# A change to a kernel

A Trainium2 kernel in raw Bass. Each change is traced through the code before it is run; then its result is given, and at the end why.

## The inputs

From the reference program:

~~~python
kernel_name = 'mk_perceiver_d2_seqx_r2_3ed189'
~~~

The reference program's inputs, by name, type and shape:

~~~text
x: float32 [8, 64, 512]
ctx_768: float32 [8, 1601, 384]
mask_BxS2_bk0: bool [8, 1601]
mask_BxS_bf1: bool [8, 64]
mask_BxS2_bf1: bool [8, 1601]
L0_xattn_ln_x_g: float32 [384]
L0_xattn_ln_x_b: float32 [384]
L0_xattn_ln_l_g: float32 [512]
L0_xattn_ln_l_b: float32 [512]
L0_xattn_qn_g: float32 [64]
L0_xattn_kn_g: float32 [64]
L0_xattn_Wq: float32 [512, 512]
L0_xattn_Wkv: float32 [1024, 384]
L0_xattn_Wlkv: float32 [1024, 512]
L0_xattn_Wo: float32 [512, 512]
L0_xattn_bo: float32 [512]
L0_attn_qkv_w: float32 [512, 1536]
L0_attn_qkv_b: float32 [1536]
L0_attn_out_w: float32 [512, 512]
L0_attn_out_b: float32 [512]
L0_ffn_Wg_s: float32 [1024, 512]
L0_ffn_Wu_s: float32 [1024, 512]
L0_ffn_Wd_s: float32 [512, 1024]
L0_ffn_Wg: float32 [8, 1024, 512]
L0_ffn_Wu: float32 [8, 1024, 512]
L0_ffn_Wd: float32 [8, 512, 1024]
L0_ffn_Wr: float32 [8, 512]
L0_ffn_rb: float32 [8]
L1_xattn_Wq: float32 [512, 128]
L1_xattn_Wk: float32 [384, 128]
L1_xattn_Wv: float32 [384, 512]
L1_xattn_W_film_in: float32 [512, 1024]
L1_xattn_b_film_in: float32 [1024]
L1_xattn_W_film_out: float32 [512, 1024]
L1_xattn_b_film_out: float32 [1024]
L1_xattn_g_norm_in: float32 [512]
L1_xattn_b_norm_in: float32 [512]
L1_xattn_g_norm_out: float32 [512]
L1_xattn_b_norm_out: float32 [512]
L1_xattn_g_ffn: float32 [512]
L1_xattn_b_ffn: float32 [512]
L1_xattn_W1: float32 [512, 2048]
L1_xattn_b1: float32 [2048]
L1_xattn_W2: float32 [2048, 512]
L1_xattn_b2: float32 [512]
L1_xattn_log_dt: float32 [512]
L1_xattn_A_re: float32 [512, 64]
L1_xattn_A_im: float32 [512, 64]
L1_xattn_C_re: float32 [512, 64]
L1_xattn_C_im: float32 [512, 64]
L1_xattn_D_skip: float32 [512]
L1_xattn_mod_gate: float32 []
L1_attn_wq: float32 [512, 512]
L1_attn_wk: float32 [512, 32]
L1_attn_wv: float32 [512, 32]
L1_attn_wo: float32 [512, 512]
L1_ffn_Wr: float32 [512, 8]
L1_ffn_W1: float32 [8, 512, 2048]
L1_ffn_W2: float32 [8, 2048, 512]
~~~

## The kernel

This version passes the check below. Parts that the changes do not touch are left out, as marked.

~~~python
from contextlib import ExitStack
import numpy as np
import concourse.bass as bass
from concourse import mybir
ALU = mybir.AluOpType
ACT = mybir.ActivationFunctionType
AXX = mybir.AxisListType.X
F32 = mybir.dt.float32
F32R = mybir.dt.float32r
BF16 = mybir.dt.bfloat16
U8 = mybir.dt.uint8
P = 128
NB, SEQ, D = 8, 64, 512
TOK = NB * SEQ
NT = TOK // P
KD = D // P
CTX, DC = 1601, 384
KC = DC // P
# ... lines 19 to 23 left out
MASKED = -1e30
FIRST = 1
class Steps:
    def __init__(self, eng, sem, base=0):
        self.eng, self.sem, self.n, self.base = eng, sem, 0, base
# ... lines 29 to 35 left out
def rows(vec, n=None):
    return vec.partition_broadcast(P)
class Core:
    def __init__(self, nc, ctx, dram, out, debug):
        self.nc, self.dram, self.out, self.debug = nc, dram, out, debug
        self.ident = ctx.enter_context(nc.sbuf_tensor("ident", [P, P], F32))
        self.eps = ctx.enter_context(nc.sbuf_tensor("eps", [P, 1], F32))
        self.zero = ctx.enter_context(nc.sbuf_tensor("zero", [P, 1, 1], F32))
        self.kern = ctx.enter_context(nc.sbuf_tensor("kern", [P, KD, SEQ], F32))
        self.x = ctx.enter_context(nc.sbuf_tensor("x", [P, NT, D], F32))
        self.hT = ctx.enter_context(nc.sbuf_tensor("hT", [P, KD, TOK], F32))
        self.hn = ctx.enter_context(nc.sbuf_tensor("hn", [P, NT, D], F32))
def tokens(dram3):
    return dram3.rearrange("b s d -> (b s) d").rearrange("(t p) d -> p t d", p=P)
class Stage:
    def __init__(self, nc, name):
        self.nc, self.name, self.ctx, self.sems = nc, name, ExitStack(), []
# ... lines 53 to 60 left out
    def sb(self, name, shape, dt=F32):
        return self.ctx.enter_context(self.nc.sbuf_tensor(f"{self.name}_{name}", shape, dt))
    def ps(self, name, shape, dt=F32):
        return self.ctx.enter_context(self.nc.psum_tensor(f"{self.name}_{name}", shape, dt))
    def sem(self, name):
        self.sems.append(self.nc.alloc_semaphore(f"{self.name}_{name}"))
        return self.sems[-1]
# ... lines 68 to 70 left out
    pe.matmul(out, left[0], right[0], start=(k == 0), stop=False)
    pe.matmul(out, left[0], right[1], start=False, stop=False)
    return pe.matmul(out, left[1], right[0], start=False, stop=(k == last_k))
# ... lines 74 to 77 left out
    def __init__(self, s, n=NT, name="norm"):
        self.n = n
        self.stats = s.sb(f"{name}_stats", [P, n, 6])
        self.mv = s.sb(f"{name}_mv", [P, n, 2])
        self.rstd = s.sb(f"{name}_rstd", [P, n])
        self.measured, self.rooted = s.sem(f"{name}_measured"), s.sem(f"{name}_rooted")
        self.normed = s.sem(f"{name}_normed")
        self.own, self.inverted = s.sem(f"{name}_own"), s.sem(f"{name}_inverted")
    def on_vector(self, dve, src, dst, turn=0):
# ... lines 87 to 108 left out
def transpose_tokens(pe, turned_psum, src, ident, ready, filled, drained=None, n=NT):
# ... lines 110 to 116 left out
def xattn0(g):
    nc, d = g.nc, g.dram
    PAIRS, SLOTS, HALVES = 4, CT + 1, 2
    PER_HALF = SLOTS // HALVES
    WIDE = PER_HALF * P
# ... lines 122 to 134 left out
    with Stage(nc, "a") as s:
        q_T = s.sb("q_T", [P, 4, TOK])
        kl_T = s.sb("kl_T", [P, 4, TOK])
        norm = Norm(s)
# ... lines 139 to 151 left out
        bias = s.sb("bias", [P, KC])
        swap = s.sb("swap", [P, P])
        both = s.sb("both", [P, P])
        mask8 = s.sb("mask8", [P, 2, WIDE], U8)
        mask = s.sb("mask", [P, WIDE], BF16)
# ... lines 157 to 164 left out
        keys = s.sb("keys", [P, 4, D])
# ... lines 166 to 170 left out
        top = s.sb("top", [P, 2, 2])
        shared_top = s.sb("shared_top", [P, 2, 2])
        total = s.sb("total", [P, 2, 2])
        share = s.sb("share", [P, 2 * PAIRS])
# ... lines 175 to 179 left out
        wq, wlk = probs_T[:, 4:8, :], probs_T[:, 8:12, :]
# ... lines 181 to 192 left out
        sc = [s.ps(f"sc{i}", [P, 2, D]) for i in range(2)]
# ... lines 194 to 196 left out
        wk_in, small_in = s.sem("wk_in"), s.sem("small_in")
        chunk_in = [s.sem(f"chunk_in{i}") for i in range(AHEAD)]
        context_in = [[s.sem(f"context_in{i}_{n}") for n in range(NG)] for i in range(2)]
        mask_in = [s.sem(f"mask_in{i}") for i in range(2)]
        dve_own, pool_own = s.sem("dve_own"), s.sem("pool_own")
# ... lines 202 to 208 left out
        turned_keys, keys_out = s.sem("turned_keys"), s.sem("keys_out")
        mask_ready, latents_ready = s.sem("mask_ready"), s.sem("latents_ready")
        scores_full, scores_out = s.sem("scores_full"), s.sem("scores_out")
        swapped, shared, exped = s.sem("swapped"), s.sem("shared"), s.sem("exped")
# ... lines 213 to 223 left out
        q_full, q_out, qk_made = s.sem("q_full"), s.sem("q_out"), s.sem("qk_made")
# ... lines 225 to 409 left out
            def invert(n):
                dve.wait_ge(totalled, n + 1)
                col = share[:, n % (2 * PAIRS):n % (2 * PAIRS) + 1]
                own.did(dve.reciprocal(col[0:SEQ, :], side[0:SEQ, DC + 2:DC + 3]))
                own.did(dve.reciprocal(latent_share[SEQ:P, :], side[SEQ:P, DC + 2:DC + 3]))
                own.did(dve.reciprocal(col[SEQ:P, :], side[SEQ:P, DC + 3:DC + 4]))
                own.wait()
                for h, scale in ((0, latent_share[SEQ:P, :]), (1, col[SEQ:P, :])):
                    latents = probs[SEQ:P, n % 2 * 2 + h, 6 * P:6 * P + SEQ]
                    dve.tensor_scalar(latents, latents, scale, None, ALU.mult).then_inc(latents_scaled, 1)
# ... lines 420 to 511 left out
            def put_keys(b, t):
                n, m = CT * b + t, size(t)
                act.wait_ge(turned_keys, n + 1)
                act.activation(k_T[:, :, t * P:t * P + m], turned[t % 2][:, :, 0:m], ACT.Copy).then_inc(keys_out, 1)
# ... lines 516 to 526 left out
            def put_mix(n):
                act.wait_ge(mix_full, n + 1)
                act.wait_ge(latents_scaled, 2 * n + 2)
                if n >= 2:
                    act.wait_ge(back_full, n - 1)
                act.activation(mixed[:, n % 2, :], mix[:, 0:DC], ACT.Copy,
                               scale=share[:, n % (2 * PAIRS):n % (2 * PAIRS) + 1]).then_inc(mix_out, 1)
# ... lines 534 to 651 left out
        def _(pe):
# ... lines 653 to 686 left out
            def scores(b, p):
# ... lines 688 to 931 left out
def causal_attention(g, name, w_dram, n_k, rope, v_dram, v_cols, wo_dram, bias_dram, scale):
    nc, d = g.nc, g.dram
    H, HD = 16, 32
    NQK = 4 + n_k
    NPROJ = NQK * (2 if rope else 1)
    with Stage(nc, name) as s:
# ... lines 938 to 940 left out
        norm = Norm(s)
# ... lines 942 to 946 left out
        scores = s.sb("scores", [P, 2, H, SEQ])
        top = s.sb("top", [P, 2, H])
        total = s.sb("total", [P, 2, H])
        probs_T = s.sb("probs_T", [P, 2, 8, P])
        o_T = s.sb("o_T", [P, 4, TOK])
        if rope:
            half = s.sb("half", [P, TOK])
            cos = s.sb("cos", [P, TOK])
            sin = s.sb("sin", [P, TOK])
        else:
            bias = s.sb("bias", [P, NQK])
# ... lines 958 to 961 left out
        qk_in, v_in, o_in, side_in = s.sem("qk_in"), s.sem("v_in"), s.sem("o_in"), s.sem("side_in")
# ... lines 963 to 966 left out
        scores_full, masked, centred = s.sem("scores_full"), s.sem("masked"), s.sem("centred")
        exped, probs_ready, probs_turned = s.sem("exped"), s.sem("probs_ready"), s.sem("probs_turned")
# ... lines 969 to 1007 left out
        def _(dve):
# ... lines 1009 to 1031 left out
            for t in range(NT):
                u = R_V + t
                dve.wait_ge(ring_full, u + 1)
                part = flat(ring[u % 4])[:, 0:v_cols]
# ... lines 1036 to 1076 left out
        def _(act):
# ... lines 1078 to 1083 left out
            def exponentiate(t):
                act.wait_ge(centred, t + 1)
                act.activation(scores[:, t % 2, :, :], scores[:, t % 2, :, :], ACT.Exp,
                               scale=scale).then_inc(exped, 1)
# ... lines 1088 to 1183 left out
TOP = 2
# ... lines 1185 to 1202 left out
def shared_and_routed_experts(g):
    nc, d = g.nc, g.dram
    F = 1024
# ... lines 1206 to 1224 left out
        for part in range(2):
# ... lines 1226 to 1250 left out
    with Stage(nc, "c") as s:
# ... lines 1252 to 1254 left out
        bias = s.sb("bias", [P, E_N])
        before = s.sb("before", [P, E_N * E_N])
        table = s.sb("table", [P, 2 * E_N + OVER * E_N])
        norm = Norm(s)
# ... lines 1259 to 1264 left out
        ones = s.sb("ones", [P, P])
# ... lines 1266 to 1275 left out
        share = s.sb("share", [P, TOP, NT])
# ... lines 1277 to 1292 left out
        routed, biased, probs_ready = s.sem("routed"), s.sem("biased"), s.sem("probs_ready")
# ... lines 1294 to 1304 left out
        def load_wide(sp, i, e):
            part = wide_source[i][1]
            sp.dma_start(w_wide[:, i % WIDE_RING], d["L0_ffn_W"][bass.ds(e, 1), part]
                         .rearrange("a p k n -> (a p) k n")).then_inc(wide_in[i % WIDE_RING], 16)
        def load_down(sp, i, e):
            part = down_source[i][1]
# ... lines 1311 to 1382 left out
        def _(dve):
# ... lines 1384 to 1389 left out
            def make_slots():
                dve.wait_ge(counted, 1)
                total = y[1][:, NT * E_N:2 * NT * E_N].rearrange("p (t e) -> p t e", t=NT)
# ... lines 1393 to 1613 left out
def capacity_experts(g):
    nc, d = g.nc, g.dram
    F = 2048
    FC = F // P
# ... lines 1618 to 1623 left out
    CHUNKS = 3
    assert 0 < REST <= 32 and 3 * CAP <= 512 < 4 * CAP
    W1_READ, W2_READ = (3, len(TRIPLES)), (len(TRIPLES) + 1, N_RING)
    with Stage(nc, "f") as s:
# ... lines 1628 to 1630 left out
        before = s.sb("before", [P, E_N * E_N])
# ... lines 1632 to 1634 left out
        norm = Norm(s)
# ... lines 1636 to 1668 left out
        pool_own, dve_own = s.sem("pool_own"), s.sem("dve_own")
        turned_full, turned_out, routed, centred = (s.sem("turned_full"), s.sem("turned_out"), s.sem("routed"),
                                                    s.sem("centred"))
        exped, gates_ready, rows_full, rows_out = (s.sem("exped"), s.sem("gates_ready"), s.sem("rows_full"),
# ... lines 1673 to 1716 left out
        def _(pool):
# ... lines 1718 to 1721 left out
            pool.affine_select(out=earlier[:], in_=earlier[:], compare_op=ALU.is_gt, fill=0.0, base=0,
                               pattern=[[P, NT], [-1, TOK]], channel_multiplier=1).then_inc(pool_own, 1)
# ... lines 1724 to 1745 left out
        def _(dve):
# ... lines 1747 to 1749 left out
            dve.wait_ge(pool_own, 3)
# ... lines 1751 to 1754 left out
            dve.tensor_tensor(probs[:], logits, stat[:].unsqueeze(2).to_broadcast([P, NT, E_N]),
                              ALU.subtract).then_inc(centred, 1)
            dve.wait_ge(exped, 1)
# ... lines 1758 to 1765 left out
            def place_tokens(e):
# ... lines 1767 to 1770 left out
                for t in range(NT):
                    mine = gate[:, t, e:e + 1]
                    own.did(dve.tensor_scalar(compared[:], row, mine, 0.0, ALU.is_gt, ALU.add,
                                              accum_out=better[:, t:t + 1]))
                    own.wait()
                    own.did(dve.scalar_tensor_tensor(out=compared[:], in0=row, scalar=mine, in1=earlier[:, t, :],
                                                     op0=ALU.is_equal, op1=ALU.mult,
                                                     accum_out=level[:, t:t + 1]))
# ... lines 1779 to 1835 left out
        def _(act):
            act.dma_start(numbers[:], d["token_numbers"]).then_inc(r_in, 16)
            norm.on_scalar(act, g.eps[:])
            for t in range(NT):
                act.wait_ge(turned_full, t + 1)
                act.activation(g.hT[:, :, t * P:(t + 1) * P], acc[t][:].rearrange("p (k n) -> p k n", k=KD),
                               ACT.Copy).then_inc(turned_out, 1)
            act.wait_ge(centred, 1)
            act.activation(probs[:], probs[:], ACT.Exp).then_inc(exped, 1)
            act.wait_ge(r_in, 80)
            act.activation(gate[:, :, E_N], numbers[:], ACT.Copy).then_inc(numbered, 1)
            act.wait_ge(pool_own, 1)
            act.dma_start(g.y_dram[0:1, :], zero[:]).then_inc(zero_stored, 16)
            for e in range(E_N):
                act.wait_ge(rows_full, e + 1)
                act.activation(gate_rows[:, e, :], acc[e % NT][:], ACT.Copy).then_inc(rows_out, 1)
# ... lines 1852 to 1857 left out
            def put_y_T(e, j):
# ... lines 1859 to 1863 left out
                act.activation(y_T[:, lo:hi, :], ring[use % 3][:, 0:(hi - lo) * CAP]
                               .rearrange("p (m n) -> p m n", m=hi - lo), ACT.Copy).then_inc(ring_out, 1)
# ... lines 1866 to 1889 left out
        def _(pe):
            pe.wait_ge(norm.normed, NT)
# ... lines 1892 to 1931 left out
            def wide(e, n):
# ... lines 1933 to 1938 left out
                for m in range(lo, hi):
                    chunk, at = divmod(m * P, F // 2)
                    i = 2 * e + chunk
                    if m in (0, FC // 2):
                        pe.wait_ge(w1_in[i % CHUNKS], 16 * (i // CHUNKS + 1))
# ... lines 1944 to 1948 left out
            def down(e, j):
# ... lines 1950 to 1952 left out
                for m in range(lo, hi):
                    chunk, at = divmod(m * P, D // 2)
                    i = 2 * e + chunk
                    if m in (0, KD // 2):
                        pe.wait_ge(w2_in[i % CHUNKS], 16 * (i // CHUNKS + 1))
# ... lines 1958 to 1992 left out
class StateSpace:
    SMALL = ("ar", "ai", "er", "rs", "rc", "wr", "wi", "nr", "ni", "t0", "t1", "t2")
    STEP = 8
    def __init__(self, s, g):
        self.g, self.s = g, s
        n = [P, KD, S4]
        self.inp = {k: s.sb(f"ss_{k}", n) for k in ("A_re", "A_im", "C_re", "C_im")}
        self.dt = s.sb("ss_dt", [P, KD])
        self.skip = s.sb("ss_skip", [P, KD])
        self.v = {k: s.sb(f"ss_{k}", n) for k in self.SMALL}
        self.fine = s.sb("ss_fine", [P, self.STEP, 2, S4])
        self.coarse = s.sb("ss_coarse", [P, self.STEP, 2, S4])
        self.tmp = s.sb("ss_tmp", [P, SEQ // 2, 2 * S4])
        self.loaded, self.own = s.sem("ss_loaded"), s.sem("ss_own")
        self.dt_ready, self.phased, self.waved, self.dt_used = (s.sem("ss_dt_ready"), s.sem("ss_phased"),
                                                                s.sem("ss_waved"), s.sem("ss_dt_used"))
        self.inverse_in, self.inverse_out = s.sem("ss_inverse_in"), s.sem("ss_inverse_out")
    def on_sync(self, sp):
        d = self.g.dram
        for k, t in self.inp.items():
            sp.dma_start(t[:], d[f"L1_xattn_{k}"]).then_inc(self.loaded, 16)
        sp.dma_start(self.dt[:], d["L1_xattn_log_dt"]).then_inc(self.loaded, 16)
        sp.dma_start(self.skip[:], d["L1_xattn_D_skip"]).then_inc(self.loaded, 16)
    def steps_on_scalar(self, act):
        act.wait_ge(self.loaded, 96)
        act.activation(self.dt[:], self.dt[:], ACT.Exp).then_inc(self.dt_ready, 1)
    def waves_on_scalar(self, act):
        v = self.v
        act.wait_ge(self.phased, 1)
        act.activation(v["er"][:], v["ar"][:], ACT.Exp).then_inc(self.waved, 1)
        act.activation(v["rs"][:], v["rs"][:], ACT.Sin).then_inc(self.waved, 1)
        act.activation(v["rc"][:], v["rc"][:], ACT.Sin).then_inc(self.waved, 1)
    def on_vector(self, dve):
        dve.wait_ge(self.inverse_in, 1)
        dve.reciprocal(self.v["t2"][:], self.v["t2"][:]).then_inc(self.inverse_out, 1)
    def on_gpsimd(self, pool):
# ... lines 2029 to 2041 left out
        for out, shift in (("rs", 0.0), ("rc", 0.25)):
            ts(a["t0"], a["ai"], 1 / (2 * np.pi), shift, ALU.mult, ALU.add)
            ts(a["t0"], a["t0"], MAGIC, -MAGIC, ALU.add, ALU.add)
            src = a["ai"]
            for part in TWO_PI:
                ts(a["t1"], a["t0"], -part, 0.0, ALU.mult, ALU.add)
                tt(a[out], src, a["t1"], ALU.add)
                src = a[out]
# ... lines 2050 to 2073 left out
        tt(a["rs"], a["t0"], a["t1"], ALU.subtract)
# ... lines 2075 to 2078 left out
        def grow(x, h, wr, wi, negated):
            br, bi = wr.to_broadcast([P, h, S4]), wi.to_broadcast([P, h, S4])
# ... lines 2081 to 2083 left out
            tt(yr, yr, t, ALU.add if negated else ALU.subtract)
            tt(yi, xi, br, ALU.mult)
            tt(t, xr, bi, ALU.mult)
            tt(yi, yi, t, ALU.subtract if negated else ALU.add)
        def square(c, wr, wi):
# ... lines 2089 to 2093 left out
            tt(wr, t0, t1, ALU.subtract)
# ... lines 2095 to 2098 left out
        for c in range(KD):
# ... lines 2100 to 2109 left out
            half = self.STEP // 2
            for j in range(2):
                shape = [P, half, self.STEP, 2 * S4]
                terms = tmp[:].rearrange("p (a b) n -> p a b n", a=half)
                tt(terms, coarse[:, j * half:(j + 1) * half, :, :].rearrange("p a i n -> p a (i n)").unsqueeze(2)
                   .to_broadcast(shape), fine[:].rearrange("p b i n -> p b (i n)").unsqueeze(1).to_broadcast(shape),
                   ALU.mult)
                n = S4
                while n:
                    out = tmp[:, :, 0:n] if n > 1 else \
                        self.g.kern[:, c, j * SEQ // 2:(j + 1) * SEQ // 2].unsqueeze(2)
# ... lines 2121 to 2127 stand in the diff
    CHUNKS = [(0, 512), (512, 1024), (1024, 1536), (1536, CTX)]
# ... lines 2129 to 2134 stand in the diff
        wq = s.sb("wq", [P, KD, P])
# ... lines 2136 to 2148 stand in the diff
        best = s.sb("best", [P, 2, 2, ROUNDS * 8])
        neg_top = s.sb("neg_top", [P, 2, 2])
        best_exp = s.sb("best_exp", [P, ROUNDS * 8])
        total = s.sb("total", [P, 2, 2])
        share = s.sb("share", [P, 2, SEQ])
        mean_T = s.sb("mean_T", [P, CT, SEQ])
        mixed = s.sb("mixed", [P, DC])
        ks = [s.ps(f"ks{i}", [P, 512]) for i in range(4)]
        mean = [s.ps(f"mean{i}", [P, 8, SEQ]) for i in range(2)]
        mix = s.ps("mix", [P, DC])
        turned = s.ps("turned", [P, KC, SEQ])
# ... lines 2160 to 2168 stand in the diff
        picked, exped, probs_ready = s.sem("picked"), s.sem("exped"), s.sem("probs_ready")
        inverted, share_ready = s.sem("inverted"), s.sem("share_ready")
        mean_full, mean_out = s.sem("mean_full"), s.sem("mean_out")
        mix_full, mix_out = s.sem("mix_full"), s.sem("mix_out")
        turned_full, turned_out = s.sem("turned_full"), s.sem("turned_out")
        block = s.block()
        def bank_of_keys(b, c):
            return ks[(b * PER_KS + c) % 4]
        def bank_of_scores(b, c, r):
            return ks[(b * PER_KS + NC + 2 * c + r) % 4]
        @block.sync
        def _(sp):
            sp.dma_start(wk[:], d["L1_xattn_Wk"]).then_inc(wk_in, 16)
            def load_turned(b):
                par = b % 2
                if b >= 2:
# ... lines 2185 to 2196 stand in the diff
                    sp.wait_ge(mix_full, b - 1)
                src = d["ctx"][b]
                sp.dma_start(context[:, par, 0:CFULL, :], src[0:CFULL * P, :].rearrange("(t p) d -> p t d", p=P)
                             ).then_inc(context_in[par], 16)
                sp.dma_start(context[0:CLAST, par, CFULL, :], src[CFULL * P:CTX, :]).then_inc(context_in[par], 16)
# ... lines 2202 to 2243 stand in the diff
            norm.on_vector(dve, g.x, g.hn)
            def pick(b, r, aside=lambda: None):
                sc = scores[:, b % KEEP, r, :]
                dve.wait_ge(scores_out, 2 * NC * b + 2 * (NC - 1) + r + 1)
                if b >= 2:
                    dve.wait_ge(exped, 2 * (b - 2) + r + 1)
                for n in range(ROUNDS):
                    src = sc if n == 0 else left[:, r, :]
                    eight = best[:, b % 2, r, 8 * n:8 * n + 8]
                    own.did(dve.max(eight, src))
                    own.wait()
                    if n == 0 and b >= 1:
                        dve.wait_ge(probs_ready, 2 * (b - 1) + r + 1)
                    ins = dve.match_replace(left[:, r, :], eight, src, MASKED)
                    if n < ROUNDS - 1:
                        own.did(ins)
# ... lines 2260 to 2266 stand in the diff
                dve.reciprocal(total[:, b % 2, :], total[:, b % 2, :]).then_inc(inverted, 1)
# ... lines 2268 to 2279 stand in the diff
                    act.activation(k_T[:, b % 2, lo:hi], bank_of_keys(b, c)[:, 0:hi - lo], ACT.Copy).then_inc(keys_out, 1)
            def put_scores(b):
                if b >= KEEP:
                    act.wait_ge(mean_full, 2 * (b - KEEP) + 2)
                for c, (lo, hi) in enumerate(CHUNKS):
                    act.wait_ge(scores_full, NC * b + c + 1)
                    for r in range(2):
                        act.activation(scores[:, b % KEEP, r, lo:hi], bank_of_scores(b, c, r)[:, 0:hi - lo],
                                       ACT.Copy).then_inc(scores_out, 1)
            def exponentials(b, r):
                act.wait_ge(picked, 2 * b + r + 1)
                if b >= 2:
                    act.wait_ge(share_ready, 2 * (b - 1))
# ... lines 2293 to 2298 stand in the diff
                own.did(act.activation(scores[:, b % KEEP, r, :], scores[:, b % KEEP, r, :], ACT.Exp, bias=top,
                                       scale=SCALE))
                own.wait()
                act.sem_inc(exped, 1)
            def put_shares(b):
                act.wait_ge(inverted, b + 1)
                if b >= 1:
                    act.wait_ge(mean_full, 2 * b)
                for r in range(2):
                    act.activation(share[:, r, :], quarter[:], ACT.Copy, scale=total[:, b % 2, r:r + 1]
                                   ).then_inc(share_ready, 1)
            def put_mean(b):
                act.wait_ge(mean_full, 2 * b + 1)
                if b >= 1:
                    act.wait_ge(mix_full, b)
                act.activation(mean_T[:, 0:8, :], mean[0][:], ACT.Copy).then_inc(mean_out, 1)
                act.wait_ge(mean_full, 2 * b + 2)
                act.activation(mean_T[:, 8:CFULL, :], mean[1][:, 0:CFULL - 8, :], ACT.Copy).then_inc(mean_out, 1)
                act.activation(mean_T[0:CLAST, CFULL, :], mean[1][0:CLAST, CFULL - 8, :], ACT.Copy).then_inc(mean_out, 1)
            def put_mix(b):
                act.wait_ge(mix_full, b + 1)
                if b >= 1:
                    act.wait_ge(turned_full, b)
                act.activation(mixed[:], mix[:], ACT.Copy).then_inc(mix_out, 1)
# ... lines 2323 to 2357 stand in the diff
                    for k in range(KC):
                        last = pe.matmul(bank_of_keys(b, c)[:, 0:hi - lo], wk[:, k, :], context_T[:, b % 2, k, lo:hi],
# ... lines 2360 to 2366 stand in the diff
                        pe.wait_ge(scores_out, 2 * NC * b + 2 * (c - 2) + 2)
                    for r in range(2):
                        half = slice(r * SEQ, (r + 1) * SEQ)
                        pe.matmul(bank_of_scores(b, c, r)[:, 0:hi - lo], q_diag[half, b, :], k_T[half, b % 2, lo:hi],
# ... lines 2371 to 2377 stand in the diff
                pe.wait_ge(share_ready, 2 * b + 2)
                pe.wait_ge(probs_ready, 2 * b + 2)
# ... lines 2380 to 2385 stand in the diff
                                         share[:, r, :], start=(r == 0), stop=(r == 1))
                    if t in (7, CFULL):
                        last.then_inc(mean_full, 1)
            def blend(b):
# ... lines 2390 to 2400 left out
                last.then_inc(mix_full, 1)
                pe.wait_ge(mix_out, b + 1)
                if b >= 1:
                    pe.wait_ge(turned_out, b)
# ... lines 2405 to 2428 stand in the diff
            pe.wait_ge(stack_ready, 2)
            for b in range(NB):
                if b + 2 < NB:
                    keys(b + 2)
# ... lines 2433 to 2444 stand in the diff
        w_down0 = s.sb("w_down0", [P, KD, D])
# ... lines 2446 to 2456 stand in the diff
        conv = s.sb("conv", [P, KD, TOK])
        hidden = s.sb("hidden", [P, FC, TOK])
        xt = s.sb("xt", [P, NT, D])
        diag = s.sb("diag", [P, 4, P])
# ... lines 2461 to 2469 stand in the diff
        film_used, turned_full, turned_out = s.sem("film_used"), s.sem("turned_full"), s.sem("turned_out")
        diag_ready, diag_used = s.sem("diag_ready"), s.sem("diag_used")
        conv_done, y_full, normed_T = s.sem("conv_done"), s.sem("y_full"), s.sem("normed_T")
        block = s.block()
        BY_TENSOR = KD // 2
# ... lines 2475 to 2488 stand in the diff
            for n, t in long.items():
                sp.dma_start(t[:], rows(d[f"L1_xattn_{n}"])).then_inc(long_in, 16)
            for q in range(4):
                if q in (1, 3):
                    sp.wait_ge(ring_full, R_IN + 2 * KD if q == 1 else R_WIDE)
                sp.dma_start(w_down[q], d["L1_xattn_W2"][:, q * KD:(q + 1) * KD, :]).then_inc(down_in[q], 16)
# ... lines 2495 to 2501 stand in the diff
                t = vecs[n]
                own.did(dve.tensor_scalar(t[:], t[:], vecs["mod_gate"][:, 0:1], None, ALU.mult))
                own.wait()
                dve.tensor_scalar(t[:, 0:KD], t[:, 0:KD], 1.0, None, ALU.add).then_inc(gates_ready, 1)
            norm.on_vector(dve, g.hn, xt)
            for t in range(NT):
                dve.wait_ge(turned_full, t + 1)
                for k in range(KD):
                    last = dve.tensor_scalar(xin[:, k, t * P:(t + 1) * P], y[t][:, k * P:(k + 1) * P],
                                             vecs["g_norm_in"][:, k:k + 1], vecs["b_norm_in"][:, k:k + 1],
# ... lines 2512 to 2520 left out
            def convolve(k):
                out = conv[:, k, :].rearrange("p (b s) -> p b s", b=NB)
                src = xin[:, k, :].rearrange("p (b s) -> p b s", b=NB)
                own.did(dve.tensor_scalar(conv[:, k, :], xin[:, k, :], g.kern[:, k, 0:1], None, ALU.mult))
                for l in range(1, SEQ):
                    own.wait()
                    own.did(dve.scalar_tensor_tensor(out=out[:, :, l:SEQ], in0=src[:, :, 0:SEQ - l],
# ... lines 2528 to 2532 left out
            for k in range(KD):
# ... lines 2534 to 2540 left out
                dve.tensor_tensor(conv[:, k, :], conv[:, k, :], g.hT[:, k, :], ALU.add).then_inc(conv_done, 1)
# ... lines 2542 to 2545 left out
            norm.on_vector(dve, xt, g.hn, 1)
# ... lines 2547 to 2553 left out
            dve.wait_ge(long_in, 16 * len(long))
# ... lines 2555 to 2569 left out
        def _(act):
            norm.on_scalar(act, g.eps[:])
            for m in range(KD):
                act.wait_ge(ring_full, m + 1)
                act.activation(value_T[:, m, :], ring[m % 4][:], ACT.Copy).then_inc(ring_out, 1)
            act.wait_ge(gates_ready, 2)
            for n in range(2 * KD):
                bias = vecs["b_film_in" if n < KD else "b_film_out"]
                if n == KD + BY_TENSOR:
                    for i in range((KD - BY_TENSOR) * SEQ):
# ... lines 2580 to 2582 left out
                        act.activation(diag[:, i % 4, :], g.ident[:], ACT.Copy,
                                       scale=g.kern[:, k, l:l + 1]).then_inc(diag_ready, 1)
                if n >= 2:
                    act.wait_ge(film_used, n - 1)
                for j in range(2):
                    u = R_IN + 2 * n + j
                    act.wait_ge(ring_full, u + 1)
                    act.activation(film[:, n % 2, j, :], ring[u % 4][:], ACT.Identity,
                                   bias=bias[:, j * KD + n % KD:j * KD + n % KD + 1],
                                   scale=vecs["mod_gate"][:, 0:1]).then_inc(ring_out, 1)
            norm.on_scalar(act, g.eps[:], 1)
            for m in range(FC):
                u = R_WIDE + m
                act.wait_ge(ring_full, u + 1)
                act.activation(hidden[:, m, :], ring[u % 4][:], ACT.Gelu,
                               bias=vecs["b1"][:, m:m + 1]).then_inc(ring_out, 1)
            norm.on_scalar(act, g.eps[:], 2)
        @block.tensor
        def _(pe):
            pe.wait_ge(w_v_in, 16)
# ... lines 2603 to 2608 left out
            pe.wait_ge(norm.normed, NT)
# ... lines 2610 to 2614 left out
            pe.wait_ge(w_film_in, 32)
            for n in range(2 * KD):
                w = w_in_film if n < KD else w_out_film
                if n == KD + BY_TENSOR:
                    pe.wait_ge(film_used, KD)
                    pe.wait_ge(turned_out, NT)
                    for i in range((KD - BY_TENSOR) * SEQ):
                        k, l = BY_TENSOR + i // SEQ, i % SEQ
                        out = y[k][:].rearrange("p (b s) -> p b s", b=NB)
                        src = xin[:, k, :].rearrange("p (b s) -> p b s", b=NB)
# ... lines 2625 to 2640 left out
            pe.wait_ge(norm.normed, 2 * NT)
# ... lines 2642 to 2646 left out
            pe.wait_ge(w_in, 16)
# ... lines 2648 to 2705 left out
def build(nc, dram, out, stages=range(6)):
    with ExitStack() as ctx:
        g = Core(nc, ctx, dram, out, None)
        constants(g)
        if 0 in stages:
            g.latents_dram = nc.dram_tensor("latent_probs", [SEQ, NB, D], F32, kind="Internal").ap()
            g.mixed_dram = nc.dram_tensor("mixed_context", [P, KC, 8, TOK], F32, kind="Internal").ap()
# ... lines 2713 to 2717 left out
            g.dispatch_dram = nc.dram_tensor("dispatched", [15 * P, D], F32, kind="Internal").ap()
            g.y_dram = nc.dram_tensor("expert_rows", [15 * P, D], F32, kind="Internal").ap()
            shared_and_routed_experts(g)
        if 3 in stages:
# ... lines 2722 to 2730 stand in the diff
        if 5 in stages:
            capacity_experts(g)
        write_out(g)
def lay(w):
    k, n = w.shape
    return np.ascontiguousarray(w.reshape(k // P, P, n).transpose(1, 0, 2))
def layout(inputs):
    a = {k: np.asarray(v) for k, v in inputs.items()}
# ... lines 2739 to 2741 left out
    o["ctx_T"] = np.ascontiguousarray(a["ctx_768"].reshape(NB, CTX, KC, P).transpose(0, 3, 2, 1))
# ... lines 2743 to 2764 left out
    wide = np.stack([w.transpose(0, 2, 1).reshape(E_N + 1, KD, P, 2, D).transpose(0, 3, 2, 1, 4) for w in (gate, up)],
# ... lines 2766 to 2772 left out
    o["mask_ctx1"] = a["mask_BxS2_bf1"]
    o["mask_text"] = a["mask_BxS_bf1"].reshape(-1)
    for n in ("Wq", "Wk", "Wv", "W_film_in", "W_film_out", "W1", "W2"):
        o[f"L1_xattn_{n}"] = lay(a[f"L1_xattn_{n}"])
    for n in ("g_norm_in", "b_norm_in", "g_ffn", "b_ffn", "b_film_in", "b_film_out", "b1", "log_dt", "D_skip"):
        o[f"L1_xattn_{n}"] = np.ascontiguousarray(a[f"L1_xattn_{n}"].reshape(-1, P).T)
# ... lines 2779 to 2793 left out
    wq, wk = a["L1_attn_wq"].T.reshape(D, 16, 32), a["L1_attn_wk"]
# ... lines 2795 to 2806 left out
def kernel(**inputs):
# ... lines 2808 to 2811 left out
    dram = {n: nc.dram_tensor(f"in_{n}", v.shape, mybir.dt.from_np(v.dtype), kind="ExternalInput").ap()
# ... lines 2813 to 2817 left out
~~~

## The check

Each version is built for the chip and then run in the instruction-level simulator with its race detector on. The run must end, and the outputs must be finite and agree with the reference within bounds. A version can fail by a data race, a semaphore race, a deadlock, NaN or inf, wrong values, a read of memory that it has not written, or a refusal by the build. The simulator fills memory that was never written with NaN and refuses most reads of bytes that still belong to an earlier tile.

## Change 1, to the kernel above

~~~diff
--- before.py
+++ after.py
@@ -2121,7 +2121,7 @@
                     tt(out, tmp[:, :, 0:n], tmp[:, :, n:2 * n], ALU.add)
                     n //= 2
         tt(self.g.kern[:, :, 0], self.g.kern[:, :, 0], self.skip[:], ALU.add)
-def xattn1_context(g, c_T):
+def xattn1_context(g, early):
     nc, d = g.nc, g.dram
     HD, HEADS, ROUNDS = 32, 4, 4
     SCALE = 1.0 / float(np.sqrt(32.0))
@@ -2129,6 +2129,9 @@
     NC = len(CHUNKS)
     PER_KS = 3 * NC
     KEEP = 3
+    FIRST_TILES = 8
+    FIRST_COLS = FIRST_TILES * P
+    c_T = early.c_T
     def size(t):
         return P if t < CFULL else CLAST
     with Stage(nc, "d2") as s:
@@ -2136,13 +2139,13 @@
         wk = s.sb("wk", [P, KC, P])
         norm = Norm(s)
         q_diag = s.sb("q_diag", [P, NB, P])
-        ones = s.sb("ones", [P, P], BF16)
+        one_batch = s.sb("one_batch", [P, NB, P], BF16)
         stack = s.sb("stack", [P, SEQ])
         quarter = s.sb("quarter", [P, SEQ])
         context = s.sb("context", [P, 2, CT, DC])
         context_T = s.sb("context_T", [P, 2, KC, CTX])
-        mask8 = s.sb("mask8", [P, 2, CTX], U8)
-        mask = s.sb("mask", [P, 2, CTX], BF16)
+        mask8 = s.sb("mask8", [P, CTX], U8)
+        mask = s.sb("mask", [P, CTX], BF16)
         k_T = s.sb("k_T", [P, 2, CTX])
         scores = s.sb("scores", [P, KEEP, 2, CTX])
         left = s.sb("left", [P, 2, CTX])
@@ -2160,9 +2163,10 @@
         wk_in, wq_in = s.sem("wk_in"), s.sem("wq_in")
         context_in = [s.sem(f"context_in{i}") for i in range(2)]
         context_T_in = [[s.sem(f"context_T_in{i}_{c}") for c in range(NC)] for i in range(2)]
-        mask_in = [s.sem(f"mask_in{i}") for i in range(2)]
+        mask_in = s.sem("mask_in")
         pool_own, dve_own, act_own = s.sem("pool_own"), s.sem("dve_own"), s.sem("act_own")
         mask8_ready, mask_ready, stack_ready = s.sem("mask8_ready"), s.sem("mask_ready"), s.sem("stack_ready")
+        one_batch_ready, last_exped = s.sem("one_batch_ready"), s.sem("last_exped")
         h_full, h_out, q_full, q_out = s.sem("h_full"), s.sem("h_out"), s.sem("q_full"), s.sem("q_out")
         keys_full, keys_out = s.sem("keys_full"), s.sem("keys_out")
         scores_full, scores_out = s.sem("scores_full"), s.sem("scores_out")
@@ -2185,12 +2189,6 @@
                     sp.wait_ge(keys_full, NC * (b - 1))
                 for c, (lo, hi) in enumerate(CHUNKS):
                     sp.dma_start(context_T[:, par, :, lo:hi], d["ctx_T"][b][:, :, lo:hi]).then_inc(context_T_in[par][c], 16)
-            def load_mask(b):
-                if b >= 2:
-                    sp.wait_ge(mask_ready, b - 1)
-                for r in range(2):
-                    sp.dma_start(mask8[r * SEQ:r * SEQ + 1, b % 2, :], d["mask_ctx1"][b:b + 1, :]
-                                 ).then_inc(mask_in[b % 2], 16)
             def load_context(b):
                 par = b % 2
                 if b >= 2:
@@ -2202,42 +2200,34 @@
             load_turned(0)
             sp.dma_start(wq[:], d["L1_xattn_Wq"]).then_inc(wq_in, 16)
             sp.wait_ge(mask8_ready, 1)
-            load_mask(0)
+            for r in range(2):
+                sp.dma_start(mask8[r * SEQ:r * SEQ + NB, :], d["mask_ctx1"]).then_inc(mask_in, 16)
             load_turned(1)
-            load_mask(1)
             load_context(0)
             load_turned(2)
             load_context(1)
             load_turned(3)
             for b in range(2, NB):
-                load_mask(b)
                 load_context(b)
                 if b + 2 < NB:
                     load_turned(b + 2)
+            early.load(sp, d)
         @block.gpsimd
         def _(pool):
             pool.memset(mask8[:], 1).then_inc(mask8_ready, 1)
-            pool.memset(ones[:], 1.0).then_inc(pool_own, 1)
             pool.tensor_tensor(stack[:], g.ident[:, 0:SEQ], g.ident[:, SEQ:P], ALU.add).then_inc(stack_ready, 1)
+            pool.memset(q_diag[:], 0.0).then_inc(pool_own, 1)
             pool.wait_ge(stack_ready, 1)
             pool.tensor_scalar(quarter[:], stack[:], 1.0 / HEADS, 0.0, ALU.mult, ALU.add).then_inc(stack_ready, 1)
-            pool.memset(q_diag[:], 0.0).then_inc(pool_own, 1)
-            def prepare(b):
-                par = b % 2
-                pool.wait_ge(mask_in[par], 32 * (b // 2 + 1))
-                if b >= 2:
-                    pool.wait_ge(scores_full, NC * (b - 1))
-                pool.tensor_scalar(mask[:, par, :], mask8[:, par, :], -MASKED, MASKED, ALU.mult,
-                                   ALU.add).then_inc(mask_ready, 1)
-            prepare(0)
-            prepare(1)
+            pool.tensor_scalar(one_batch[:], stack[:, 0:NB].unsqueeze(2).to_broadcast([P, NB, P]), 1.0, 0.0, ALU.mult,
+                               ALU.add).then_inc(one_batch_ready, 1)
+            pool.wait_ge(mask_in, 32)
+            pool.tensor_scalar(mask[:], mask8[:], -MASKED, MASKED, ALU.mult, ALU.add).then_inc(mask_ready, 1)
             for b in range(NB):
-                for r in range(2):
+                for r in range(1 if b == NB - 1 else 2):
                     pool.wait_ge(exped, 2 * b + r + 1)
                     sc = scores[:, b % KEEP, r, :]
                     pool.tensor_tensor(sc, sc, left[:, r, :], ALU.subtract).then_inc(probs_ready, 1)
-                    if r == 0 and b + 2 < NB:
-                        prepare(b + 2)
         @block.vector
         def _(dve):
             own = Steps(dve, dve_own)
@@ -2260,7 +2250,7 @@
                         own.wait()
                     else:
                         ins.then_inc(picked, 1)
-                    if n == 0:
+                    if n == 1:
                         aside()
             def invert(b):
                 dve.wait_ge(exped, 2 * b + 2)
@@ -2268,12 +2258,25 @@
             for b in range(NB):
                 pick(b, 0, (lambda: invert(b - 1)) if b else lambda: None)
                 pick(b, 1)
-            invert(NB - 1)
+            b = NB - 1
+            sc = scores[:, b % KEEP, 1, :]
+            dve.wait_ge(exped, 2 * b + 1)
+            dve.wait_ge(last_exped, 1)
+            dve.reciprocal(total[:, b % 2, :], total[:, b % 2, :]).then_inc(inverted, 1)
+            dve.wait_ge(inverted, b + 1)
+            dve.wait_ge(mean_full, 2 * b)
+            for r in range(2):
+                dve.tensor_scalar(share[:, r, :], quarter[:], total[:, b % 2, r:r + 1], None, ALU.mult
+                                  ).then_inc(share_ready, 1)
+            for j, part in enumerate((slice(0, FIRST_COLS), slice(FIRST_COLS, CTX))):
+                dve.wait_ge(last_exped, 3 + 2 * j)
+                dve.tensor_tensor(sc[:, part], sc[:, part], left[:, 1, part], ALU.subtract).then_inc(probs_ready, 1)
         @block.scalar
         def _(act):
             own = Steps(act, act_own)
-            def put_keys(b):
-                for c, (lo, hi) in enumerate(CHUNKS):
+            def put_keys(b, chunks=range(NC)):
+                for c in chunks:
+                    lo, hi = CHUNKS[c]
                     act.wait_ge(keys_full, NC * b + c + 1)
                     if b >= 2 and c == 0:
                         act.wait_ge(scores_full, NC * (b - 1))
@@ -2293,6 +2296,13 @@
                 top = neg_top[:, b % 2, r:r + 1]
                 own.did(act.activation(top, best[:, b % 2, r, 0:1], ACT.Copy, scale=-SCALE))
                 own.wait()
+                if b == NB - 1 and r == 1:
+                    act.activation(best_exp[:], best[:, b % 2, r, :], ACT.Exp, bias=top, scale=SCALE,
+                                   accum_out=total[:, b % 2, r:r + 1]).then_inc(last_exped, 1)
+                    for part in (slice(0, FIRST_COLS), slice(FIRST_COLS, CTX)):
+                        for t in (left[:, r, part], scores[:, b % KEEP, r, part]):
+                            act.activation(t, t, ACT.Exp, bias=top, scale=SCALE).then_inc(last_exped, 1)
+                    return
                 own.did(act.activation(best_exp[:], best[:, b % 2, r, :], ACT.Exp, bias=top, scale=SCALE,
                                        accum_out=total[:, b % 2, r:r + 1]))
                 own.did(act.activation(left[:, r, :], left[:, r, :], ACT.Exp, bias=top, scale=SCALE))
@@ -2323,35 +2333,39 @@
                 act.wait_ge(turned_full, b + 1)
                 act.activation(c_T[:, :, b * SEQ:(b + 1) * SEQ], turned[:], ACT.Copy).then_inc(turned_out, 1)
             norm.on_scalar(act, g.eps[:])
-            put_keys(0)
             for t in range(NT):
                 act.wait_ge(h_full, t + 1)
                 act.activation(g.hT[:, :, t * P:(t + 1) * P], mean[t % 2][:].rearrange("p (k u) n -> p k (u n)", k=KD),
                                ACT.Copy).then_inc(h_out, 1)
-            act.wait_ge(pool_own, 2)
+            put_keys(0, (0, 1))
+            act.wait_ge(pool_own, 1)
             act.wait_ge(q_full, 1)
             for h in range(HEADS):
                 r = slice(h * HD, (h + 1) * HD)
-                act.activation(q_diag[r, :, h % 2 * SEQ:(h % 2 + 1) * SEQ],
-                               ks[0][r, :].rearrange("p (b q) -> p b q", b=NB), ACT.Copy).then_inc(q_out, 1)
+                act.activation(q_diag[r, :, h % 2 * SEQ:(h % 2 + 1) * SEQ], mean[0][r, :, :], ACT.Copy).then_inc(q_out, 1)
+            put_keys(0, (2, 3))
             put_scores(0)
             put_keys(1)
             put_scores(1)
             act.wait_ge(stack_ready, 2)
             for b in range(NB):
                 exponentials(b, 0)
+                if b >= 1:
+                    put_mix(b - 1)
                 if b + 2 < NB:
                     put_keys(b + 2)
                 exponentials(b, 1)
                 if b + 2 < NB:
                     put_scores(b + 2)
-                put_shares(b)
+                if b < NB - 1:
+                    put_shares(b)
                 put_mean(b)
-                put_mix(b)
+            put_mix(NB - 1)
         @block.tensor
         def _(pe):
-            def keys(b):
-                for c, (lo, hi) in enumerate(CHUNKS):
+            def keys(b, chunks=range(NC)):
+                for c in chunks:
+                    lo, hi = CHUNKS[c]
                     pe.wait_ge(context_T_in[b % 2][c], 16 * (b // 2 + 1))
                     if b >= 1:
                         pe.wait_ge(scores_out, 2 * NC * (b - 1) + 4 + c + 1)
@@ -2360,7 +2374,6 @@
                                          start=(k == 0), stop=(k == KC - 1))
                     last.then_inc(keys_full, 1)
             def score(b):
-                pe.wait_ge(mask_ready, b + 1)
                 for c, (lo, hi) in enumerate(CHUNKS):
                     pe.wait_ge(keys_out, NC * b + max(c + 1, min(2 * c + 2, NC)))
                     if c >= 2:
@@ -2371,7 +2384,7 @@
                                   start=True, stop=False)
                     for r in range(2):
                         half = slice(r * SEQ, (r + 1) * SEQ)
-                        last = pe.matmul(bank_of_scores(b, c, r)[:, 0:hi - lo], ones[half, :], mask[half, b % 2, lo:hi],
+                        last = pe.matmul(bank_of_scores(b, c, r)[:, 0:hi - lo], one_batch[half, b, :], mask[half, lo:hi],
                                          start=False, stop=True)
                     last.then_inc(scores_full, 1)
             def average(b):
@@ -2380,6 +2393,8 @@
                 if b >= 1:
                     pe.wait_ge(mean_out, 3 * b)
                 for t in range(CT):
+                    if b == NB - 1 and t == FIRST_TILES:
+                        pe.wait_ge(probs_ready, 2 * b + 3)
                     m = size(t)
                     for r in range(2):
                         last = pe.matmul(mean[t // 8][0:m, t % 8, :], scores[:, b % KEEP, r, t * P:t * P + m],
@@ -2405,24 +2420,26 @@
                 for k in range(KC):
                     last = pe.matmul(turned[:, k, :], mixed[:, k * P:(k + 1) * P], stack[:], start=True, stop=True)
                 last.then_inc(turned_full, 1)
-            pe.wait_ge(wk_in, 16)
-            keys(0)
-            pe.wait_ge(norm.normed, NT)
-            for t in range(NT):
+            for t in range(NT):
+                pe.wait_ge(norm.normed, t + 1)
                 if t >= 2:
                     pe.wait_ge(h_out, t - 1)
                 for k in range(KD):
                     last = pe.transpose(mean[t % 2][:].rearrange("p (k u) n -> p k (u n)", k=KD)[:, k, :],
                                         g.hn[:, t, k * P:(k + 1) * P], g.ident[:])
                 last.then_inc(h_full, 1)
+            pe.wait_ge(wk_in, 16)
+            keys(0, (0, 1))
             pe.wait_ge(h_out, NT)
             pe.wait_ge(wq_in, 16)
-            pe.wait_ge(keys_out, NC)
             for k in range(KD):
-                last = pe.matmul(ks[0][:], wq[:, k, :], g.hT[:, k, :], start=(k == 0), stop=(k == KD - 1))
+                last = pe.matmul(mean[0][:].rearrange("p b q -> p (b q)"), wq[:, k, :], g.hT[:, k, :], start=(k == 0),
+                                 stop=(k == KD - 1))
             last.then_inc(q_full, 1)
+            keys(0, (2, 3))
             pe.wait_ge(q_out, HEADS)
-            pe.wait_ge(pool_own, 1)
+            pe.wait_ge(one_batch_ready, 1)
+            pe.wait_ge(mask_ready, 1)
             score(0)
             keys(1)
             score(1)
@@ -2433,12 +2450,29 @@
                     score(b + 2)
                 average(b)
                 blend(b)
-def film_and_mlp(g, c_T):
+class Early:
+    def __init__(self, s):
+        self.c_T = s.sb("c_T", [P, KC, TOK])
+        self.w_v = s.sb("w_v", [P, KC, D])
+        self.mask8 = s.sb("mask8", [P, TOK], U8)
+        self.vecs = {n: s.sb(f"v_{n}", [P, k]) for n, k in (("g_norm_in", KD), ("b_norm_in", KD), ("g_ffn", KD),
+                                                            ("b_ffn", KD), ("b_film_in", 2 * KD), ("b_film_out", 2 * KD),
+                                                            ("b1", 2048 // P), ("mod_gate", 1))}
+        self.w_v_in, self.v_in = s.sem("w_v_in"), s.sem("v_in")
+        self.v_count = 16 * (len(self.vecs) + 1)
+    def load(self, sp, d):
+        sp.dma_start(self.w_v[:], d["L1_xattn_Wv"]).then_inc(self.w_v_in, 16)
+        sp.dma_start(self.mask8[:], rows(d["mask_text"])).then_inc(self.v_in, 16)
+        for n, t in self.vecs.items():
+            src = rows(d[f"L1_xattn_{n}"]) if n == "mod_gate" else d[f"L1_xattn_{n}"]
+            sp.dma_start(t[:], src).then_inc(self.v_in, 16)
+def film_and_mlp(g, early):
     nc, d = g.nc, g.dram
     F = 2048
     FC = F // P
+    c_T, w_v, mask8, vecs = early.c_T, early.w_v, early.mask8, early.vecs
+    w_v_in, v_in = early.w_v_in, early.v_in
     with Stage(nc, "d3") as s:
-        w_v = s.sb("w_v", [P, KC, D])
         w_in_film = s.sb("w_in_film", [P, KD, 2 * D])
         w_out_film = s.sb("w_out_film", [P, KD, 2 * D])
         w_wide = s.sb("w_wide", [P, KD, F])
@@ -2446,11 +2480,7 @@
         halves = [w[:, 2 * i:2 * i + 2, :].rearrange("p a (c n) -> p (a c) n", c=2)
                   for w in (w_in_film, w_out_film) for i in range(2)]
         w_down = [w_down0[:]] + halves[0:3]
-        vecs = {n: s.sb(f"v_{n}", [P, k]) for n, k in (("g_norm_in", KD), ("b_norm_in", KD), ("g_ffn", KD),
-                                                       ("b_ffn", KD), ("b_film_in", 2 * KD), ("b_film_out", 2 * KD),
-                                                       ("b1", FC), ("mod_gate", 1))}
         long = {n: s.sb(f"r_{n}", [P, D]) for n in ("b2", "g_norm_out", "b_norm_out")}
-        mask8 = s.sb("mask8", [P, TOK], U8)
         value_T = s.sb("value_T", [P, KD, TOK])
         film = s.sb("film", [P, 2, 2, TOK])
         xin = s.sb("xin", [P, KD, TOK])
@@ -2461,9 +2491,9 @@
         norm = Norm(s)
         ring = [s.ps(f"ring{i}", [P, TOK]) for i in range(4)]
         y = [s.ps(f"y{i}", [P, D]) for i in range(NT)]
-        v_in, long_in = s.sem("v_in"), s.sem("long_in")
+        long_in = s.sem("long_in")
         down_in = [s.sem(f"down_in{q}") for q in range(4)]
-        w_v_in, w_film_in, w_in = s.sem("w_v_in"), s.sem("w_film_in"), s.sem("w_in")
+        w_film_in, w_in = s.sem("w_film_in"), s.sem("w_in")
         own_dve = s.sem("own_dve")
         masked, gates_ready = s.sem("masked"), s.sem("gates_ready")
         ring_full, ring_out = s.sem("ring_full"), s.sem("ring_out")
@@ -2475,14 +2505,8 @@
         R_IN = KD
         R_OUT = R_IN + 2 * KD
         R_WIDE = R_OUT + 2 * KD
-        V_IN = 16 * (len(vecs) + 1)
         @block.sync
         def _(sp):
-            sp.dma_start(mask8[:], rows(d["mask_text"])).then_inc(v_in, 16)
-            for n, t in vecs.items():
-                src = rows(d[f"L1_xattn_{n}"]) if n == "mod_gate" else d[f"L1_xattn_{n}"]
-                sp.dma_start(t[:], src).then_inc(v_in, 16)
-            sp.dma_start(w_v[:], d["L1_xattn_Wv"]).then_inc(w_v_in, 16)
             sp.dma_start(w_in_film[:], d["L1_xattn_W_film_in"]).then_inc(w_film_in, 16)
             sp.dma_start(w_out_film[:], d["L1_xattn_W_film_out"]).then_inc(w_film_in, 16)
             sp.dma_start(w_wide[:], d["L1_xattn_W1"]).then_inc(w_in, 16)
@@ -2495,7 +2519,7 @@
         @block.vector
         def _(dve):
             own = Steps(dve, own_dve)
-            dve.wait_ge(v_in, V_IN)
+            dve.wait_ge(v_in, early.v_count)
             for k in range(KC):
                 dve.tensor_tensor(c_T[:, k, :], c_T[:, k, :], mask8[:], ALU.mult).then_inc(masked, 1)
             for n in ("b_film_in", "b_film_out"):
@@ -2722,9 +2746,9 @@
             if 2 not in stages:
                 state_space_alone(g)
             with Stage(nc, "d") as s:
-                c_T = s.sb("c_T", [P, KC, TOK])
-                xattn1_context(g, c_T)
-                film_and_mlp(g, c_T)
+                early = Early(s)
+                xattn1_context(g, early)
+                film_and_mlp(g, early)
         if 4 in stages:
             causal_attention(g, "e", "L1_attn_qk", 1, True, "L1_attn_wv", 32, "L1_attn_wo", None,
                              1.0 / float(np.sqrt(32.0)))
~~~

### Trace

1. The diff, hunk by hunk:
- Signature, `FIRST_TILES = 8`, `FIRST_COLS = 1024`, `c_T = early.c_T`.
- Buffers: `ones` becomes `one_batch` [P, 8, 128] BF16; `mask8` and `mask` lose their batch parity.
- Semaphores: a single `mask_in`; new `one_batch_ready` and `last_exped`.
- Sync: `load_mask` goes; two DMAs fill `mask8` rows 0-7 and 64-71; `early.load` comes last.
- Pool: `prepare` goes; `one_batch` and `mask` are made once; the last batch subtracts only r=0.
- Vector: `aside()` runs at n == 1; the last inversion, shares and r=1 subtraction move here, the latter in two parts.
- Scalar: `put_keys` by chunks; the split exponential for b=7, r=1; q is read from `mean[0]`; `put_mix` is delayed by one batch.
- Tensor: `keys` by chunks, new prologue order, q in `mean[0]`, mask matmul with `one_batch`, an extra wait on `probs_ready` at t=8.
- `Early` holds `c_T`, `w_v`, `mask8`, `vecs` and two semaphores; `film_and_mlp` uses them.

2. Space in d2, bytes per partition. Core: 512+4+4+1024+3·8192 = 26120. Early: 6144+6144+512+196 = 12996. d2 buffers: weights 3584, norm 144, q_diag 4096, one_batch 2048, stack and quarter 512, context 39936, context_T 38424, masks 4803, k_T 12808, scores 38424, left 12808, the small ones 672, share 512, mean_T 3328, mixed 1536, in all 163635. Total 202751. The Trainium skill's page "SBUF — State Buffer" gives about 208 KiB usable, 212992. About 10 KB stay free. PSUM still has eight banks: four `ks`, two `mean`, `mix`, `turned`.

3. Does the mask still mean the same? `stack[p, b]` is 1 where p % 64 == b, so `one_batch[half, b, :]` selects row b of each half. That row holds `mask_ctx1[b]`, turned into 0 or -1e30. Other rows get weight 0 and are finite, since `mask8` was memset to 1 over all partitions. Each r has its own half, as before. Values agree.

4. Who orders these bytes? `mask8` is memset, then `sp.wait_ge(mask8_ready, 1)`, two DMAs, `pool.wait_ge(mask_in, 32)` (the full count of both), then `mask_ready`. `one_batch` reads `stack` after `pool.wait_ge(stack_ready, 1)`. The tensor engine waits for `one_batch_ready` and `mask_ready`. `q_diag` is zeroed with `pool_own` 1, awaited by the scalar engine before its copies, and `q_out` carries that order on.

5. Prologue. Transposes use mean[0], mean[1], mean[0], mean[1], with t=2 waiting `h_out` 1 and t=3 waiting 2. Keys 0 and 1 go to ks[0] and ks[1]. q goes to mean[0] after `h_out` 4, which covers its last reader. The scalar engine drains keys 0 and 1, then q in [32, 8, 64] slices, then keys 2 and 3. The tensor engine issues in the same order and no wait points backwards. `score(0)`, c=0, needs ks[0] and ks[1], covered by `keys_out` 2; c=1 needs 4. `average(0)` rewrites mean[0] after `q_out` 4. The waits `norm.normed` t+1 rest on increments in left-out lines; the total NT is what the old wait used.

6. Can the delayed `put_mix` deadlock? At b=1 the tensor engine sits in `blend(0)` waiting `mix_out` 1. The scalar engine first does `exponentials(1, 0)`, which needs `picked` 3. `pick(1, 0)` needs scores of batch 1, put before the loop, and `probs_ready` 1. At b=4, `put_scores(4)` ran in iteration 2, after `score(4)`, which precedes `average(2)`. `invert(b-1)` at n == 1 needs `exped` 2b, made in the previous iteration from `picked` 2b, which `pick(b-1, 1)` gave. `put_shares(b-1)` then delivers the `share_ready` for `average(b-1)`. After the loop `put_mix(7)` follows `put_mean(7)`. No cycle.

7. Last batch, b=7, data on vector. `exped` 15 covers total column 0, `last_exped` 1 covers column 1. The reciprocal brings `inverted` to 8, awaited before its use. `mean_full` 14 says `average(6)` has finished with `share`; that average had waited `share_ready` 14, so all scalar increments of `share_ready` precede the vector ones to 15 and 16. `last_exped` 3 covers left and scores columns 0-1023, 5 the rest. `quarter` is ordered through the scalar engine's wait on `stack_ready` 2. The tensor engine reads t=8 onwards only after `probs_ready` 17. The new exponentials read `top` after `own.wait()`.

8. Who raises `probs_ready`? Pool: two for each of b=0..6, making 14, then one for b=7, r=0. Vector: two more for the halves of b=7, r=1. The tensor engine waits `pe.wait_ge(probs_ready, 2 * b + 2)`, which is 16, and then reads scores slot 1 for both r. Intended: pool's fifteenth plus the vector engine's first. Can 14 from pool plus 2 from vector also make 16? That needs an order between pool's fifteenth and the vector increments.

9. Search for that order. Pool's last subtract starts after `exped` 15. The vector tail waits `exped` 15, `last_exped` 1, `inverted` 8, `mean_full` 14, then `last_exped` 3 and 5. `exped` 15 is what pool waits for too, not what pool finished. `mean_full` 14 comes from `average(6)`, which waited `probs_ready` 14. The `last_exped` increments follow `picked` 16, `share_ready` 12 and `put_mix(6)` with `mix_full` 7; none needs the fifteenth. `pick(7, 1)` waits `probs_ready` 2·6+2 = 14. Nothing makes the vector engine wait for pool's fifteenth, and pool and vector are separate engines with no order of their own.

10. Consequence. With pool's last subtract slow, both vector increments can take the count from 14 to 16, and the tensor engine reads r=0 of slot 1 while pool still writes it. By likely times pool would finish first: the four rounds of `pick(7, 1)` follow `pick(7, 0)`, so the numbers may come out right. The ambiguity stands whatever the timing. The wait for 17 at t=8 needs all three increments and is unambiguous, but comes after t=0..7 are issued. The same slack is an unordered access to `scores`, met through the same wait.

11. `Early` loads. The nine `v_in` DMAs make 144 = `v_count`, awaited by vector; `w_v_in` 16 is awaited by the tensor engine in d3. The buffers and semaphores belong to the outer stage, and no d2 code touches those bytes. The scalar engine's `vecs` reads follow `gates_ready`. How a stage clears its semaphores is left out, but these are not d2's.

12. Weighing. Space, mask, prologue, deadlock and preloads close. One fault remains: the `probs_ready` wait for 16 at b=7 can be met by different sets of increments from pool and vector. It holds in the ordering on every schedule, while the wrong data needs an unusual one. The forecast is a semaphore race, with a data race on `scores` as the same defect's other face, and a pass if the detector judges only the order that occurred.

Verdict before the run: it fails with a semaphore race (chance of passing: 20 in 100).

### Result

The version failed with a semaphore race.

~~~text
SemaphoreRace: DVE (I-11822) increments semaphore 138:d2_probs_ready from 16 to 17 and is not ordered after PE (I-12989)'s wait for it >= 16, which can be met by Pool (I-11496) (incremented it to 15) and also by this update: on hardware the wait may pass after either.
~~~

## Trying a fix

Steps 8 to 10 found this. Pool's update to 15 and DVE's to 17 are unordered, so PE's wait for 16 on d2_probs_ready is ambiguous. DVE must wait for 15 before its first update; a PE wait for 17 would cure it too, but lose the split.

~~~diff
--- before.py
+++ after.py
@@ -2269,4 +2269,5 @@
                 dve.tensor_scalar(share[:, r, :], quarter[:], total[:, b % 2, r:r + 1], None, ALU.mult
                                   ).then_inc(share_ready, 1)
+            dve.wait_ge(probs_ready, 2 * b + 1)
             for j, part in enumerate((slice(0, FIRST_COLS), slice(FIRST_COLS, CTX))):
                 dve.wait_ge(last_exped, 3 + 2 * j)
~~~

With b = 7 the new wait asks for 15, all of them Pool's. Both DVE updates then follow it, so 16 means Pool's fifteenth plus DVE's first, and 17 follows every increment that was counted. Pool's fifteenth needs only exped 15, so no cycle arises. Space and counts stay the same. Share_ready has its order through mean_full 14. The remaining risk is a second fault in left-out lines, hidden by the first. Chance of passing: 90 in 100.

The patched version passed the check.

The run confirms that ordering Pool's fifteenth before both vector increments clears the report; the patched version was not run on a chip. The patch cures the fault and keeps the two-part subtraction. It gives up the overlap of Pool's last subtract with the vector engine's first half, since the wait holds the subtraction as well as its increment. The "must" of the try is too strict: a wait of the vector engine for 16 between its two increments would also order the update to 17 after both increments that the tensor engine's wait counted. A semaphore of the vector engine's own, awaited in `average` beside Pool's count, would mend it too.

## Why change 1 failed

An increment that a wait for at least a count did not count is safe when it is ordered after the wait, or after the increments that the wait counted. The vector engine's update to 17 was ordered after neither: it followed its own update to 16, but not Pool's to 15. Before the change Pool raised every `probs_ready` in its own order, so each count had one meaning.

A chip would be exposed too: with Pool late, the tensor engine reads slot 1, r = 0, of `scores` while Pool writes it. The Trainium skill's "Trainium Architecture — The Big Picture" says engines run in parallel and meet only through semaphores. No run shown here produced wrong data.

The trace in hindsight. The forecast was right, and steps 8 and 9 decided it. Step 1 is wrong in one detail: the last inversion did not move to the vector engine, since `invert(NB - 1)` already ran there; only the last shares and the r=1 subtraction moved. The byte total in step 2 recounts to 202751 and the `v_in` count in step 11 to 144. Step 5 rests on left-out lines for the `norm.normed` increments, step 11 on left-out stage clearing. Step 10's guess that Pool finishes first agrees with the message, where Pool made 15 before the vector update to 17. Step 12's doubt whether only the order that occurred is judged is settled: the check refuses the ambiguity itself. The data race on `scores` named as its other face is closed in the patched version too: the vector engine waits for Pool's 15 before its first increment, so the tensor engine's 16 implies that Pool's subtract is done.

To carry over. When part of a loop's last trip moves to a second engine that raises the same semaphore, check each wait on it for another set of unordered increments that reaches the value. Each increment that a wait does not count and that could stand in for one that it counts must be ordered after the wait or after the increments that it counts. Where one is not, let the second engine wait for the first one's increment before it adds the increment that could stand in for it, or give each engine its own count.
